# A change to a kernel

A Trainium2 kernel in raw Bass. Each change is traced through the code before it is run; then its result is given, and at the end why.

## The inputs

From the reference program:

~~~python
kernel_name = 'mk_adj_preln_d4_adj_r2_5eb3d2'
~~~

The reference program's inputs, by name, type and shape:

~~~text
x: float32 [64, 128, 64]
adj: float32 [64, 128, 128]
nodemask: bool [64, 128]
L0_gnn_W1: float32 [64, 128]
L0_gnn_b1: float32 [128]
L0_gnn_W2: float32 [128, 64]
L0_gnn_b2: float32 [64]
L1_gnn_att_W: float32 [128, 1]
L1_gnn_att_b: float32 [1]
L2_gnn_W_pre: float32 [128, 64]
L2_gnn_b_pre: float32 [64]
L2_gnn_W_post: float32 [832, 64]
L2_gnn_b_post: float32 [64]
L3_gnn_W0: float32 [64, 128]
L3_gnn_b0: float32 [128]
L3_gnn_W1: float32 [128, 128]
L3_gnn_b1: float32 [128]
L3_gnn_W2: float32 [128, 128]
L3_gnn_b2: float32 [128]
L3_gnn_Wout: float32 [128, 64]
L3_gnn_bout: float32 [64]
~~~

## The kernel

This version passes the check below. Parts that the changes do not touch are left out, as marked.

~~~python
from contextlib import ExitStack
import concourse.bass as bass
from concourse import mybir
ALU = mybir.AluOpType
ACT = mybir.ActivationFunctionType
F32 = mybir.dt.float32
BF16 = mybir.dt.bfloat16
I32 = mybir.dt.int32
U8 = mybir.dt.uint8
AX = mybir.AxisListType.X
SLOTS = 20
RING = 5
QG = 4
# ... lines 14 to 109 left out
class Steps:
    def __init__(self, eng, sem, per=0, turn=0):
        self.eng, self.sem, self.per, self.turn, self.k = eng, sem, per, turn, 0
    def __call__(self, ins):
        ins.then_inc(self.sem, 1)
# ... lines 115 to 132 left out
def build(nc, x, adj, nodemask, W, out, stop=99):
    B, N, C = x.shape
    assert N == 128 and C == 64 and B % SG == 0
    HID = W["L0_gnn_W1"].shape[1]
    QUADS, SORTS = B // QG, B // SG
    with ExitStack() as ctx:
        def sb(name, shape, dt=F32):
            return ctx.enter_context(nc.sbuf_tensor(name, shape, dt))
# ... lines 141 to 151 left out
        POS = sb("POS", [N, B, N], BF16)
        PARTS = sb("PARTS", [N, 3, B, C], BF16)
        identf = sb("identf", [N, N])
        identb = sb("identb", [N, N], BF16)
        offdiag = sb("offdiag", [N, N], BF16)
        upper = sb("upper", [N, N], BF16)
# ... lines 158 to 169 left out
        def take(shape, dt=F32):
            size = 1
            for s in shape[1:]:
                size *= s
            words = size if dt == F32 or dt == I32 else size // 2
            a = used[0]
            used[0] += words
            assert used[0] <= ROOM, used[0]
            piece = room[0:shape[0], a:a + words]
            if dt != F32:
                piece = piece.bitcast(dt)
            names = "abcd"[:len(shape) - 1]
            if len(names) > 1:
                piece = piece.rearrange("p (" + " ".join(names) + ") -> p " + " ".join(names),
                                        **{n: s for n, s in zip(names, shape[1:])})
            return piece
        centred, squared, var_ready, root_ready, mean_ready, h_ready, norm_step = [
            ctx.enter_context(nc.semaphore(n)) for n in ("centred", "squared", "var", "root", "mean", "h", "norm_step")]
        def stage_norm(n, loads=None):
            used[0] = 0
            CH = B // 4
# ... lines 191 to 193 left out
            bc = [N, CH, C]
            with nc.Block() as block:
# ... lines 196 to 200 left out
                def _(pool):
                    with pool.Fori(0, 4) as t:
                        ch = bass.ds(t * CH, CH)
                        pool.wait_ge(mean_ready, t + 5 * n + 2)
                        nc.gpsimd.tensor_tensor(xc[:, ch], X[:, ch], mean[:, ch].unsqueeze(2).broadcast_to(bc),
                                                ALU.add).then_inc(centred, 1)
                @block.scalar
                def _(act):
                    with act.Fori(0, 4) as t:
                        ch = bass.ds(t * CH, CH)
                        act.wait_ge(centred, t + 4 * n + 1)
                        nc.scalar.activation(sq[:, ch], xc[:, ch], ACT.Square).then_inc(squared, 1)
                    act.wait_ge(var_ready, 4 * n + 4)
                    act.wait_ge(mean_ready, 5 * n + 1)
                    nc.scalar.activation(root, var, ACT.Sqrt, bias=eps, scale=1.0 / C).then_inc(root_ready, 1)
                @block.vector
                def _(dve):
# ... lines 218 to 230 left out
                    with dve.Fori(0, 4) as t:
                        ch = bass.ds(t * CH, CH)
                        nc.vector.scalar_tensor_tensor(out=H[:, ch], in0=xc[:, ch], scalar=0.0,
                                                       in1=rstd[:, ch].unsqueeze(2).broadcast_to(bc),
                                                       op0=ALU.max, op1=ALU.mult).then_inc(h_ready, 1)
        def hot_slot(dve, s, r, hot, hot_ready, slot_ready):
# ... lines 237 to 239 left out
            nc.vector.tensor_scalar(hot[k], POS[:, bass.ds(s * SG, SG), :].rearrange("p g i -> p (g i)"), float(r + 1),
                                    None, ALU.is_equal).then_inc(hot_ready[k], 1)
        def gather_slot(pe, s, r, hot, hot_ready, slot_ready, pad, pad_sign, piece):
            k = r % RING
            pe.wait_ge(hot_ready[k], s * (SLOTS // RING) + r // RING + 1)
            nc.tensor.matmul(piece, pad_sign, pad[:, r, bass.ds(s * SG, SG)].unsqueeze(2).broadcast_to([N, SG, C]),
                             start=True, stop=True)
            for g in range(SG):
                for part in range(3):
                    mm = nc.tensor.matmul(piece[:, g, :], hot[k][:, g * N:(g + 1) * N],
                                          PARTS[:, part, bass.ds(s * SG + g, 1), :].rearrange("p a c -> p (a c)"),
                                          start=False, stop=True, skip_group_check=True)
            mm.then_inc(slot_ready[k], 1)
        def absent_slots(eng, step, pad):
# ... lines 254 to 264 stand in the diff
            natT = POS
            rem, rem2, above, keep = [[take([N, QG, N], BF16) for _ in range(2)] for _ in range(4)]
            off_rank, off_count = [[take([N, QG, N]) for _ in range(2)] for _ in range(2)]
            P = [take([N, QG, N], BF16) for _ in range(3)]
            nb, half, cond, up, skip, large, divisor, twice, key = [take([N, B]) for _ in range(9)]
# ... lines 270 to 273 left out
            sq = [take([N, XQ, C]) for _ in range(2)]
            rest, rest2 = [[take([N, QG, C]) for _ in range(2)] for _ in range(2)]
            bc, bq = [N, QG, N], [N, XQ, C]
            adj_in = [sem(f"fr_adj_in{u}") for u in range(A_RING)]
            x_in = [sem(f"fr_x_in{c}") for c in range(CHUNKS)]
            (mask_in, weights_in, made, mask_row, mask_turned, tables, last_ready, nb_ready, col) = [sem("fr_" + n) for n in (
                "mask_in", "weights_in", "made", "mask_row", "mask_turned", "tables", "last_ready", "nb_ready", "col")]
            (turned, at_ready, nat_ready, turned_nat, natT_ready, weighed_nb, ranked, keyed, above_ready, counted, rem_ready, paired,
             P_ready, off_ranked, PT_ready, pos_ready, moved, kept, summed, placed, off_counted, count1_ready, degrees, weighed) = [
                sem("fr_" + n) for n in (
                    "turned", "at_ready", "nat_ready", "turned_nat", "natT_ready", "weighed_nb", "ranked", "keyed", "above_ready", "counted",
                    "rem_ready", "paired", "P_ready", "off_ranked", "PT_ready", "pos_ready", "moved", "kept", "summed", "placed",
# ... lines 286 to 289 left out
            def quad(q):
                return slice(q * QG, q * QG + QG)
            def chunk(c):
                return slice(c * XQ, c * XQ + XQ)
            with ExitStack() as ps:
                swap, rank, kb, rb, both, cum, cs = [ps.enter_context(nc.psum_tensor("fr_" + n, [N, QG, N], F32)) for n in (
                    "swap", "rank", "kb", "rb", "both", "cum", "cs")]
                small = ps.enter_context(nc.psum_tensor("fr_small", [N, 512], F32))
                rc, mT, degree_by_rank, degree = [small[:, a:a + w] for a, w in ((0, QG), (64, B), (128, B), (192, B))]
                turn_bank, turn_nat_bank = (swap, rank), (kb, rb)
                block = ps.enter_context(nc.Block())
                @block.sync
                def _(sp):
                    def load(q):
                        sp.dma_start(A[q % A_RING], adj[quad(q)].rearrange("g i j -> i g j")).then_inc(adj_in[q % A_RING], 16)
# ... lines 305 to 314 left out
                    sp.dma_start(mrow8[0:B, :], nodemask).then_inc(mask_in, 16)
                    for q in range(A_RING, QUADS):
                        sp.wait_ge(turned, q - A_RING + 1)
                        sp.wait_ge(nat_ready, q - A_RING + 1)
                        load(q)
                        if q == A_RING or q == A_RING + 3:
                            load_nodes(2 if q == A_RING else 3)
# ... lines 322 to 329 left out
                def _(pool):
                    G = nc.gpsimd
                    step = Steps(pool, made)
                    step(G.memset(identf[:], 0.0))
                    step(G.memset(onesb[:], 1.0))
                    step.wait()
                    step(G.affine_select(out=identf[:], in_=identf[:], compare_op=ALU.not_equal,
                                         fill=1.0, base=0, pattern=[[-1, N]], channel_multiplier=1))
                    step(G.affine_select(out=offdiag[:], in_=onesb[:], compare_op=ALU.not_equal,
# ... lines 339 to 344 stand in the diff
                    for t, pattern, base, mult in ((number, [[0, 1]], 0, 1), (minus_number, [[0, 1]], 0, -1), (back, [[0, 1]], N - 1, -1),
                                                   (order, [[1, N]], 0, 0), (slot_no[:], [[1, SLOTS]], 0, 0)):
                        step(G.iota(t, pattern=pattern, base=base, channel_multiplier=mult,
                                    allow_small_or_imprecise_dtypes=True))
                    step(G.memset(onesf[:], 1.0))
                    step(G.memset(one, 1.0))
                    step.wait()
                    off = offdiag[:].unsqueeze(1).broadcast_to(bc)
                    def no_self(q):
                        pool.wait_ge(adj_in[q % A_RING], q // A_RING * 16 + 16)
                        G.tensor_tensor(nat[:, quad(q), :], A[q % A_RING], off, ALU.mult).then_inc(nat_ready, 1)
                    def centre(c):
                        pool.wait_ge(nm_mean, c + 1)
                        G.tensor_tensor(xc[:, chunk(c), :], X[:, chunk(c), :], mean[:, chunk(c)].unsqueeze(2).broadcast_to(bq),
                                        ALU.add).then_inc(nm_centred, 1)
                    def without_hi(q):
# ... lines 361 to 364 left out
                        G.tensor_tensor(rest[q % 2], H[:, quad(q), :], PARTS[:, 0, quad(q), :], ALU.subtract).then_inc(nm_r1, 1)
                    def without_mid(q):
# ... lines 367 to 369 left out
                        G.tensor_tensor(rest2[q % 2], rest[q % 2], PARTS[:, 1, quad(q), :], ALU.subtract).then_inc(nm_r2, 1)
                    for q in range(QUADS):
                        no_self(q)
                        if q % 4 == 3:
# ... lines 374 to 382 stand in the diff
                        pe.wait_ge(adj_in[q % A_RING], q // A_RING * 16 + 16)
                        if q >= 2:
                            pe.wait_ge(at_ready, q - 1)
                        for g in range(QG):
                            mm = nc.tensor.transpose(turn_bank[q % 2][:, g, :], A[q % A_RING][:, g, :], identf[:])
                        mm.then_inc(turned, 1)
                    def turn_nat(q):
                        pe.wait_ge(nat_ready, q + 1)
                        if q >= 2:
                            pe.wait_ge(natT_ready, q - 1)
                        for g in range(QG):
                            mm = nc.tensor.matmul(turn_nat_bank[q % 2][:, g, :], nat[:, q * QG + g, :], identb[:], start=True, stop=True)
                        mm.then_inc(turned_nat, 1)
                    def sum_degrees(q):
                        pe.wait_ge(natT_ready, q + 1)
                        for g in range(q * QG, q * QG + QG):
                            mm = nc.tensor.matmul(degree[:, g:g + 1], natT[:, g, :], onesb[:, 0:1], start=True, stop=True)
                        mm.then_inc(weighed_nb, 1)
# ... lines 401 to 408 stand in the diff
                        nc.tensor.matmul(kb[:], times, natT[:, quad(q), :], start=True, stop=False)
                        nc.tensor.matmul(kb[:], onesb[:], last.unsqueeze(1).broadcast_to(bc), start=False, stop=True).then_inc(keyed, 1)
                    def rank_degrees(q):
                        for g in range(QG):
                            mm = nc.tensor.matmul(degree_by_rank[:, q * QG + g:q * QG + g + 1], keep[q % 2][:, g, :], onesb[:, 0:1],
                                                  start=True, stop=True)
                        mm.then_inc(weighed, 1)
# ... lines 416 to 423 stand in the diff
                        for g in range(QG):
                            nc.tensor.matmul(rc[:, g:g + 1], above[q % 2][:, g, :], onesb[:, 0:1], start=True, stop=True)
                        nc.tensor.matmul(rb[:], onesb[:], above[q % 2], start=True, stop=True).then_inc(counted, 1)
# ... lines 427 to 436 left out
                    def move(q):
                        pe.wait_ge(pos_ready, q + 1)
                        pe.wait_ge(P_ready, q + 1)
# ... lines 440 to 445 left out
                    def slots(q):
                        pe.wait_ge(kept, q + 1)
                        if q > 0:
                            pe.wait_ge(placed, q)
# ... lines 450 to 456 stand in the diff
                        if 0 < q <= QUADS:
                            turn_nat(q - 1)
                        if q >= 2:
                            sum_degrees(q - 2)
                    pe.wait_ge(mask_row, 1)
                    nc.tensor.transpose(mT, mrow[0:B, :], identf[0:B, 0:B]).then_inc(mask_turned, 1)
                    pe.wait_ge(last_ready, 1)
                    pe.wait_ge(at_ready, QUADS)
                    pe.wait_ge(natT_ready, QUADS)
# ... lines 466 to 483 stand in the diff
                    def keep_turned(q):
                        act.wait_ge(turned, q + 1)
                        nc.scalar.copy(AT[:, quad(q), :], turn_bank[q % 2][:]).then_inc(at_ready, 1)
                    def keep_turned_nat(q):
                        act.wait_ge(turned_nat, q + 1)
                        nc.scalar.copy(natT[:, quad(q), :], turn_nat_bank[q % 2][:]).then_inc(natT_ready, 1)
                    def keep_moved(q):
                        act.wait_ge(moved, q + 1)
                        if q >= 2:
                            act.wait_ge(summed, q - 1)
                            act.wait_ge(placed, q - 1)
                            act.wait_ge(weighed, q - 1)
                        nc.scalar.copy(keep[q % 2], swap[:]).then_inc(kept, 1)
                    def ranks_back(q):
# ... lines 498 to 506 stand in the diff
                        if q >= 2:
                            act.wait_ge(count1_ready, q - 1)
                        nc.scalar.activation(off_count[q % 2], cs[:], ACT.Square, bias=minus_number).then_inc(off_counted, 1)
                        act.wait_ge(off_counted, q + 1)
                        nc.scalar.activation(COUNT1[:, some].rearrange("n p i e -> n p e i"),
                                             off_count[q % 2].rearrange("n (p e) i -> n p e i", e=2),
                                             ACT.Relu, bias=one, scale=-1.0).then_inc(count1_ready, 1)
                    def square(c):
# ... lines 515 to 517 left out
                        nc.scalar.activation(sq[c % 2], xc[:, chunk(c), :], ACT.Square).then_inc(nm_squared, 1)
                    def take_root(c):
                        act.wait_ge(nm_var, c + 1)
                        nc.scalar.activation(root[:, chunk(c)], var[:, chunk(c)], ACT.Sqrt, bias=eps, scale=1.0 / C).then_inc(nm_root, 1)
                    def hi(q):
                        act.wait_ge(nm_h, q // 4 + 1)
                        nc.scalar.copy(PARTS[:, 0, quad(q), :], H[:, quad(q), :]).then_inc(nm_hi, 1)
                    def mid(q):
                        act.wait_ge(nm_r1, q + 1)
                        nc.scalar.copy(PARTS[:, 1, quad(q), :], rest[q % 2]).then_inc(nm_mid, 1)
                    def lo(q):
# ... lines 529 to 535 stand in the diff
                        if q > 0:
                            keep_turned_nat(q - 1)
                        if q % 4 == 0 and q > 0:
                            square(q // 4 - 1)
# ... lines 540 to 543 left out
                    for t in range(QUADS + 2):
                        if t < QUADS:
                            ranks_back(t)
                        if t >= 2:
                            counts(t - 2)
                        if t < QUADS:
# ... lines 550 to 559 stand in the diff
                    V.memset(eps, LN_EPS).then_inc(tables, 1)
                    def node_sums(c):
                        dve.wait_ge(x_in[c], 16)
                        V.tensor_reduce(total[:, chunk(c)], X[:, chunk(c), :], AX, ALU.add).then_inc(nm_total, 1)
# ... lines 564 to 568 left out
                    def scale(c):
                        dve.wait_ge(nm_root, c + 1)
                        V.reciprocal(rstd[:, chunk(c)], root[:, chunk(c)]).then_inc(nm_rstd, 1)
                        dve.wait_ge(nm_rstd, c + 1)
                        V.scalar_tensor_tensor(out=H[:, chunk(c), :], in0=xc[:, chunk(c), :], scalar=0.0,
# ... lines 574 to 580 stand in the diff
                    step.k = 1
                    step(V.memset(nothing, 0.0))
                    step(V.tensor_scalar(evens, slot_no[:], 2.0, number, ALU.mult, ALU.is_le))
                    step(V.tensor_scalar(PADS, slot_no[:], number, BIG, ALU.is_ge, ALU.mult))
# ... lines 585 to 590 left out
                    for n, (tau, w) in enumerate(TAUS):
                        step(V.tensor_scalar(at, number, tau, -tau, ALU.mult, ALU.add))
# ... lines 593 to 610 left out
                    scale(0)
                    variance(1)
                    variance(2)
                    scale(1)
                    variance(3)
                    scale(2)
                    scale(3)
                    cstep = Steps(dve, col)
# ... lines 619 to 622 left out
                    dve.wait_ge(nb_ready, 2)
                    cstep(V.tensor_scalar(key, nb, float(N), back, ALU.mult, ALU.add))
                    cstep(V.tensor_scalar(half, nb, 0.5, 0.25, ALU.mult, ALU.add))
# ... lines 626 to 638 stand in the diff
                        if q >= 2:
                            dve.wait_ge(counted, q - 1)
# ... lines 641 to 654 stand in the diff
                        if q >= 3:
                            dve.wait_ge(moved, q - 2)
                        V.tensor_tensor(P[q % 3], order.unsqueeze(1).broadcast_to(bc), rc.unsqueeze(2).broadcast_to(bc),
                                        ALU.is_equal).then_inc(P_ready, 1)
                    def neighbours(q):
                        dve.wait_ge(paired, q + 1)
                        V.scalar_tensor_tensor(out=POS[:, quad(q), :], in0=both[:], scalar=0.0, in1=nat[:, quad(q), :],
                                               op0=ALU.is_equal, op1=ALU.mult).then_inc(pos_ready, 1)
                    def place(q):
                        dve.wait_ge(summed, q + 1)
                        V.tensor_tensor(POS[:, quad(q), :], cum[:], keep[q % 2], ALU.mult).then_inc(placed, 1)
                    for t in range(QUADS + 2):
# ... lines 667 to 672 left out
                        if t >= 2:
                            place(t - 2)
                    dve.wait_ge(weighed, QUADS)
                    V.tensor_copy(count[:], degree_by_rank).then_inc(degrees, 1)
        def stage_selection():
# ... lines 678 to 683 left out
            class Turn:
# ... lines 685 to 704 left out
                def lay_out(self):
# ... lines 706 to 709 left out
                    for layer in layers:
                        rows = []
                        for two in twos(layer, home):
                            want_min, want_max = two[0][4:]
                            one, other = [c[0] for c in two], [c[1] for c in two]
# ... lines 715 to 718 left out
                            free += [w for w in one + other if w >= slots and w not in high]
                            for n, c in enumerate(two):
                                home[c[2]], home[c[3]] = low[n] if want_min else None, high[n] if want_max else None
                            rows.append((one, other, low, high))
# ... lines 723 to 744 left out
            with ExitStack() as ps:
# ... lines 746 to 752 left out
                def _(pe):
                    def gather_turn(n):
                        t = turns[n]
                        for h in range(t.chunks):
                            pe.wait_ge(hot_ready, marks_before[n] + (h + 1) * t.chunk)
                            for b in range(t.blocks):
# ... lines 759 to 764 left out
                                nc.tensor.matmul(gat[k][:, 0:t.piece_pairs * t.chunk * t.width], onesb[:],
                                                 nothing.broadcast_to([N, t.piece_pairs * t.chunk * t.width]), start=True, stop=True)
                                for r in range(t.chunk):
                                    slot = h * t.chunk + r
                                    for odd in range(2):
                                        nc.tensor.matmul(to_all[odd * C:odd * C + C, :, r, :], PADS[:, slot:slot + 1].broadcast_to([N, C]),
                                                         COUNT1[:, some_pairs, t.some_ranks, odd],
                                                         start=False, stop=True, skip_group_check=True)
                                for p in range(t.piece_pairs):
                                    for odd in range(2):
# ... lines 775 to 777 left out
                                        for part in range(3):
                                            mm = nc.tensor.matmul(
                                                to, PARTS[:, part, t.s * t.graphs + g, :], marks, start=False, stop=True, skip_group_check=True)
# ... lines 781 to 811 left out
                def _(act):
# ... lines 813 to 823 left out
                    def keep_weights(n):
# ... lines 825 to 827 left out
                        for m in range(t.used):
                            done = orders_before[n] + m
                            act.wait_ge(spread, done + 1)
                            nc.scalar.copy(t.om[:, m, :], omp[done % 2][:, 0:t.cols]).then_inc(kept, 1)
# ... lines 832 to 845 left out
                def _(dve):
                    step = Steps(dve, sorting)
                    def mark(n, r):
                        t = turns[n]
                        nc.vector.tensor_scalar(t.hot[r // t.chunk][:, :, r % t.chunk, :], POS[:, t.some_graphs, t.some_ranks],
                                                float(r + 1), None, ALU.is_equal).then_inc(hot_ready, 1)
# ... lines 852 to 886 left out
        def stage_return():
# ... lines 888 to 893 left out
            with ExitStack() as ps:
# ... lines 895 to 898 left out
                def _(pool):
                    staged.begin(pool)
                    with pool.Fori(0, QUADS // 2) as i:
                        for u in range(2):
# ... lines 903 to 906 left out
                            nc.gpsimd.tensor_copy(p4[u], PT[:, bass.ds(q * QG, QG), :]).then_inc(staged.sem, 1)
# ... lines 908 to 950 left out
        def stage_first():
            nonlocal PT, COUNT1, AGG, WEIGHTS, PADS, nothing
            used[0] = 0
            PT, AGG = take([N, B, N], BF16), take([N, B // 2, N])
            COUNT1 = AGG.rearrange("n p i -> n (p i)").bitcast(BF16).rearrange("n (p i e) -> n p i e", i=N, e=2)
            WEIGHTS = take([N, ORDERS], BF16)
# ... lines 957 to 962 left out
        PT = COUNT1 = AGG = WEIGHTS = PADS = nothing = None
# ... lines 964 to 1114 left out
        def stage_mlp():
# ... lines 1116 to 1123 left out
            with ExitStack() as ps:
# ... lines 1125 to 1173 left out
                def _(act):
                    def lift(s):
# ... lines 1176 to 1178 left out
                        nc.scalar.copy(oT[s % 2], tp[s % 2][:]).then_inc(lifted, 1)
                    def rectify(s):
# ... lines 1181 to 1183 left out
                        nc.scalar.activation(hid[s % 2][:, 0, :], hp[s % 2][:, 0, :], ACT.Relu, bias=b1[:]).then_inc(low_half, 1)
                    def bias(s):
# ... lines 1186 to 1188 left out
                        nc.scalar.activation(yT[s % 2].rearrange("p a n -> p (a n)"), fp[:], ACT.Identity,
                                             bias=b2[:]).then_inc(biased, 1)
# ... lines 1191 to 1219 left out
        def stage_columns():
# ... lines 1221 to 1224 left out
            sd, t1, am, dn, rd, sa, na, rt, zc, zm, lp, lm, at, rz, one = [take([N, B]) for _ in range(15)]
            with nc.Block() as block:
# ... lines 1227 to 1238 left out
                def _(act):
                    nc.scalar.activation(sq, H[:], ACT.Square).then_inc(squared, 1)
# ... lines 1241 to 1243 left out
                    nc.scalar.activation(lp, zm, ACT.Ln, bias=one[:, 0:1]).then_inc(act_done, 1)
                    nc.scalar.activation(lm, zm, ACT.Ln, bias=one[:, 0:1], scale=-1.0).then_inc(act_done, 1)
# ... lines 1246 to 1302 left out
        def stage_pairs():
# ... lines 1304 to 1313 left out
            one, e_scale, last_row = take([N, 1]), take([N, 1]), take([N, N])
            with ExitStack() as ps:
# ... lines 1316 to 1320 left out
                def _(pool):
                    P = nc.gpsimd
                    def scale(q):
                        quad = slice(q * QG, q * QG + QG)
# ... lines 1325 to 1423 left out
                def _(act):
                    A = nc.scalar.activation
                    def roots(q):
# ... lines 1427 to 1430 left out
                        A(m, m, ACT.Exp, scale=-0.5).then_inc(rooted, 1)
                    def copy_columns(q):
# ... lines 1433 to 1435 left out
                        nc.scalar.copy(JT[q % 2][0:JR], tj[0:JR]).then_inc(j_copied, 1)
                        if q >= 2:
                            act.wait_ge(den_formed, q - 1)
                        A(ET[q % 2][0:ER], tj[0:ER], ACT.Copy, scale=e_scale[0:ER, :]).then_inc(e_copied, 1)
# ... lines 1440 to 1442 left out
                        nc.scalar.copy(GT[q % 2][0:GR], tg[0:GR]).then_inc(g_copied, 1)
                    def artanh_logs(q):
# ... lines 1445 to 1447 left out
                        A(a_[q % 2], d_[q % 2], ACT.Ln, bias=one).then_inc(log_plus, 1)
                        A(b_[q % 2], d_[q % 2], ACT.Ln, bias=one, scale=-1.0).then_inc(log_minus, 1)
                    def sigmoid(q):
                        b = b_[q % 2]
                        act.wait_ge(logit_ready, q + 1)
                        A(b, b, ACT.Exp, scale=-1.0).then_inc(exp_ready, 1)
                        act.wait_ge(exp_ready, q + 1)
                        A(b, b, ACT.Ln, bias=one).then_inc(soft_ready, 1)
                        act.wait_ge(soft_ready, q + 1)
                        A(b, b, ACT.Exp, scale=-1.0).then_inc(sig_ready, 1)
# ... lines 1458 to 1518 left out
        def stage_expmap():
            HALF = B // 2
# ... lines 1521 to 1528 left out
            S = SUMS[:, :, 0:C]
            bc = [N, HALF, C]
            def b(c, h):
                return c[:, halves[h]].unsqueeze(2).broadcast_to(bc)
            with nc.Block() as block:
# ... lines 1534 to 1546 left out
                def _(act):
                    for g in range(HALF):
                        ins = nc.scalar.activation(t[:, g, :], S[:, g, :], ACT.Copy, scale=cox[:, g:g + 1])
                    ins.then_inc(scaled, 1)
                    nc.scalar.activation(warm[:, 0:1], coef[:, 0:1], ACT.Sqrt)
                    for h in range(2):
                        act.wait_ge(clipped, h + 1)
                        nc.scalar.activation(a[:, halves[h]], u[:, halves[h]], ACT.Square).then_inc(squared, 1)
# ... lines 1555 to 1636 left out
        def stage_counts():
            kept, summed, placed, degreed, col, logged = [sem("ct_" + n) for n in (
                "kept", "summed", "placed", "degreed", "col", "logged")]
            one, t, amp, att = take([N, 1]), take([N, B]), take([N, B]), take([N, B])
            keepT = [take([N, SG, N], BF16) for _ in range(3)]
            HALF = 4
            with ExitStack() as ps:
                cum = [ps.enter_context(nc.psum_tensor(f"ct_cum{u}", [N, SG, N], F32)) for u in range(2)]
# ... lines 1645 to 1647 left out
                def _(sp):
                    sp.dma_start(bias[:, 0:C], W["L2_gnn_b_pre"].partition_broadcast(N)).then_inc(pna_loaded, 16)
                    sp.dma_start(bias[:, 2 * C:3 * C], W["L2_gnn_b_post"].partition_broadcast(N)).then_inc(pna_loaded, 16)
# ... lines 1651 to 1678 left out
                def _(act):
                    act.wait_ge(col, 2)
                    nc.scalar.activation(t, degree, ACT.Ln, bias=one).then_inc(logged, 1)
                @block.vector
                def _(dve):
# ... lines 1684 to 1689 left out
                    def place(s):
                        dve.wait_ge(kept, s + 1)
                        dve.wait_ge(summed, s + 1)
                        V.tensor_tensor(POS[:, s * SG:s * SG + SG, :], cum[s % 2][:], keepT[s % 3], ALU.mult).then_inc(placed, 1)
# ... lines 1694 to 1716 left out
        def stage_neighbour_terms():
# ... lines 1718 to 1721 left out
            with ExitStack() as ps:
# ... lines 1723 to 1725 left out
                def quad(q):
                    return slice(q * QG, q * QG + QG)
# ... lines 1728 to 1732 left out
                def _(pool):
                    def take_lo(q):
                        pool.wait_ge(mid, q + 1)
                        nc.gpsimd.tensor_tensor(PARTS[:, 2, quad(q), :], ra[q % 2], PARTS[:, 1, quad(q), :], ALU.subtract).then_inc(lo, 1)
# ... lines 1737 to 1770 left out
                def _(act):
                    def lift(q):
# ... lines 1773 to 1775 left out
                        nc.scalar.copy(hT[q % 2], tp[q % 2][:, 0:2, :]).then_inc(lifted, 1)
                    def split(q):
                        act.wait_ge(kept, q + 1)
                        nc.scalar.copy(PARTS[:, 0, quad(q), :], PQ[:, quad(q), C:2 * C]).then_inc(hi, 1)
                        nc.scalar.activation(PQ[:, quad(q), 2 * C:3 * C], PQ[:, quad(q), C:2 * C], ACT.Square)
                    def take_mid(q):
                        act.wait_ge(r1, q + 1)
                        nc.scalar.copy(PARTS[:, 1, quad(q), :], ra[q % 2]).then_inc(mid, 1)
# ... lines 1784 to 1791 left out
                def _(dve):
                    V = nc.vector
                    def keep(q):
                        dve.wait_ge(formed, (q + 1) * QG)
                        V.tensor_tensor(by_parity(PQ[:, quad(q), 0:2 * C]), formed_part(q, 0, 2 * C),
                                        bias[:, 0:2 * C].unsqueeze(1).unsqueeze(1).broadcast_to([N, 2, 2, 2 * C]), ALU.add).then_inc(kept, 1)
                        V.tensor_tensor(by_parity(X[:, quad(q), :]), by_parity(X[:, quad(q), :]), formed_part(q, 2 * C, 3 * C),
                                        ALU.add).then_inc(owned, 1)
                    def rest(q):
# ... lines 1801 to 1804 left out
                        V.tensor_tensor(ra[q % 2], PQ[:, quad(q), C:2 * C], PARTS[:, 0, quad(q), :], ALU.subtract).then_inc(r1, 1)
# ... lines 1806 to 1811 left out
        def stage_extremes():
# ... lines 1813 to 1817 left out
            minus, twice = take([N, N], BF16), take([N, N], BF16)
            most, least = [[take([N, 2, SG, C]) for _ in range(2)] for _ in range(2)]
            with ExitStack() as ps:
# ... lines 1821 to 1859 left out
                def _(dve):
                    V = nc.vector
                    def mark(n):
# ... lines 1863 to 1865 left out
                        for half in range(2):
                            V.tensor_scalar(hot[2 * (n % DEEP) + half], POS[:, s * SG:s * SG + SG, :].rearrange("p g i -> p (g i)"),
                                            float(2 * p + half + 1), None, ALU.is_equal).then_inc(marked, 1)
# ... lines 1869 to 1900 left out
        def stage_pna():
# ... lines 1902 to 1911 left out
            bc = [N, QG, C]
            with ExitStack() as ps:
# ... lines 1914 to 1917 left out
                def quad(q):
                    return slice(q * QG, q * QG + QG)
                @block.gpsimd
                def _(pool):
                    P = nc.gpsimd
                    def share_own(q):
                        if q >= 2:
                            pool.wait_ge(m_turned, q - 1)
                        P.tensor_tensor(M4[q % 2][:, :, 0:C], PQ[:, quad(q), 0:C], share[:, quad(q)].unsqueeze(2).broadcast_to(bc), ALU.mult).then_inc(shared, 1)
                    def lift_extremes(q):
                        P.tensor_tensor(M4[q % 2][:, :, C:2 * C], PQ[:, quad(q), 0:C], MAXQ[:, quad(q), :], ALU.add).then_inc(lifted, 1)
                        P.tensor_tensor(M4[q % 2][:, :, 2 * C:3 * C], PQ[:, quad(q), 0:C], MINQ[:, quad(q), :], ALU.add).then_inc(lifted, 1)
# ... lines 1930 to 1932 left out
                    def add(q):
# ... lines 1934 to 1937 left out
                        P.tensor_tensor(X[:, quad(q), :], o12[q % 2][:, :, 0, :], o4[q % 2], ALU.add).then_inc(added, 1)
# ... lines 1939 to 1984 left out
                def _(act):
                    S = nc.scalar
                    def widen(q):
                        if q >= 2:
                            act.wait_ge(summed, q - 1)
                        S.copy(ATf[q % 2], AT[:, quad(q), :]).then_inc(widened, 1)
                    def square_mean(q):
# ... lines 1992 to 1994 left out
                        S.activation(sq, mq[q % 2][:, :, 0:C], ACT.Square).then_inc(msq, 1)
                    def root(q):
                        act.wait_ge(floored, q + 1)
                        S.activation(M4[q % 2][:, :, 3 * C:4 * C], M4[q % 2][:, :, 3 * C:4 * C], ACT.Sqrt, bias=eps).then_inc(rooted, 1)
                    def copy_aggregates(q):
# ... lines 2000 to 2002 left out
                        for half in range(2):
                            S.copy(MT[q % 2][:, 2 * half:2 * half + 2], mt[:, 2 * half:2 * half + 2]).then_inc(m_copied, 1)
# ... lines 2005 to 2017 left out
                def _(dve):
                    V = nc.vector
                    def scale(q):
# ... lines 2021 to 2023 left out
                        V.tensor_tensor(mq[q % 2], ag[:], rdeg[:, quad(q)].unsqueeze(2).broadcast_to([N, QG, 2 * C]), ALU.mult).then_inc(scaled, 1)
# ... lines 2025 to 2035 left out
                    def finish(q):
# ... lines 2037 to 2041 left out
                        V.tensor_tensor(o4[q % 2], jo[q % 2][:, :, 0, :], X[:, quad(q), :], ALU.add).then_inc(owned, 1)
# ... lines 2043 to 2060 left out
        def stage_gcn():
# ... lines 2062 to 2070 left out
            with ExitStack() as ps:
# ... lines 2072 to 2077 left out
                def quad(q):
                    return slice(q * QG, q * QG + QG)
                @block.sync
                def _(sp):
                    for q in range(QUADS):
                        sp.wait_ge(added, q + 1)
                        sp.dma_start(out[quad(q)].rearrange("g i c -> i g c"), X[:, quad(q), :]).then_inc(stored, 16)
                    sp.wait_ge(stored, QUADS * 16)
                @block.gpsimd
                def _(pool):
                    def widen(q):
                        if q >= 2 * RING_AT:
                            pool.wait_ge(summed[LAYERS - 1], q - 2 * RING_AT + 1)
                        nc.gpsimd.tensor_copy(ATf[q % (2 * RING_AT)], AT[:, quad(q), :]).then_inc(widened, 1)
                    def add(q):
                        pool.wait_ge(masked, q + 1)
                        nc.gpsimd.tensor_tensor(X[:, quad(q), :], X[:, quad(q), :], y2[q % 2], ALU.add).then_inc(added, 1)
# ... lines 2095 to 2160 left out
                def _(act):
                    def lift(q):
# ... lines 2163 to 2165 left out
                        nc.scalar.copy(hT, tp[:, 0:2, :]).then_inc(lifted, 1)
                    def rectify(q, layer):
# ... lines 2168 to 2172 left out
                        nc.scalar.activation(hid[layer], ap[layer][:], ACT.Relu).then_inc(rectified[layer], 1)
# ... lines 2174 to 2180 left out
                def _(dve):
# ... lines 2182 to 2196 left out
                    def out_bias(q):
                        dve.wait_ge(joined, q + 1)
                        V.tensor_tensor(y1[q % 2], op[:, 0:QG, :], bo.unsqueeze(1).broadcast_to([N, QG, C]), ALU.add).then_inc(out_biased, 1)
# ... lines 2200 to 2217 left out
        def stage_aggregation():
# ... lines 2219 to 2222 left out
            wcat, wm, bias = take([N, 3 * C]), take([N, 2, 3, C]), take([N, 3 * C])
# ... lines 2224 to 2279 left out
~~~

## The check

Each version is built for the chip and then run in the instruction-level simulator with its race detector on. The run must end, and the outputs must be finite and agree with the reference within bounds. A version can fail by a data race, a semaphore race, a deadlock, NaN or inf, wrong values, a read of memory that it has not written, or a refusal by the build. The simulator fills memory that was never written with NaN and refuses most reads of bytes that still belong to an earlier tile.

## Change 1, to the kernel above

~~~diff
--- before.py
+++ after.py
@@ -254,11 +254,11 @@
             for r in range(SLOTS):
                 step(eng.tensor_scalar(pad[:, r, :], count[:], float(r), BIG, ALU.is_le, ALU.mult))
         def stage_front():
-            A_RING, XQ = 6, 16
+            A_RING, XQ, MARK = 6, 16, 1024.0
             CHUNKS = B // XQ
             number, back, minus_number, one, eps = [take([N, 1]) for _ in range(5)]
             order, last, times = take([N, N]), take([N, N], BF16), take([N, N], BF16)
-            mrow8, mrow = take([N, N // 4]), take([N, N])
+            mrow8, mrow, marker = take([N, N // 4]), take([N, N]), take([N, N], BF16)
             mrow8 = mrow8.bitcast(U8)
             A = [take([N, QG, N]) for _ in range(A_RING)]
             nat = take([N, B, N], BF16)
@@ -339,6 +339,7 @@
                                          fill=0.0, base=0, pattern=[[-1, N]], channel_multiplier=1))
                     step.wait()
                     step(G.tensor_copy(identb[:], identf[:]))
+                    step(G.tensor_scalar(marker, identf[:], MARK, None, ALU.mult))
                     step(G.affine_select(out=upper[:], in_=onesb[:], compare_op=ALU.is_ge,
                                          fill=0.0, base=0, pattern=[[1, N]], channel_multiplier=-1))
                     step(G.memset(times, float(N)))
@@ -374,9 +375,13 @@
                             centre(q // 4)
                     pool.wait_ge(mask_in, 16)
                     G.tensor_copy(mrow[0:B, :], mrow8[0:B, :]).then_inc(mask_row, 1)
+                    def ranks_one_hot(q):
+                        pool.wait_ge(off_ranked, q + 1)
+                        G.tensor_scalar(PT[:, quad(q), :], off_rank[q % 2], number, None, ALU.is_equal).then_inc(PT_ready, 1)
                     for q in range(QUADS):
                         without_hi(q)
                         without_mid(q)
+                        ranks_one_hot(q)
                 @block.tensor
                 def _(pe):
                     def turn(q):
@@ -401,8 +406,10 @@
                     def rank_and_key(q):
                         if q > 0:
                             pe.wait_ge(rem_ready, q)
+                        nc.tensor.matmul(rank[:], marker, nat[:, quad(q), :], start=True, stop=True)
                         for g in range(QG):
-                            mm = nc.tensor.matmul(rank[:, g, :], natT[:, q * QG + g, :], upper[:], start=True, stop=True)
+                            mm = nc.tensor.matmul(rank[:, g, :], natT[:, q * QG + g, :], upper[:], start=False, stop=True,
+                                                  skip_group_check=True)
                         mm.then_inc(ranked, 1)
                         if q > 0:
                             pe.wait_ge(above_ready, q)
@@ -416,8 +423,8 @@
                     def place(q):
                         if q > 0:
                             pe.wait_ge(P_ready, q)
-                        if q >= 2:
-                            rank_degrees(q - 2)
+                        if q >= 3:
+                            rank_degrees(q - 3)
                         pe.wait_ge(above_ready, q + 1)
                         if q > 0:
                             pe.wait_ge(off_ranked, q)
@@ -450,7 +457,7 @@
                             pe.wait_ge(off_counted, q)
                         nc.tensor.matmul(cum[:], upper[:], keep[q % 2], start=True, stop=True)
                         nc.tensor.matmul(cs[:], onesb[:], keep[q % 2], start=True, stop=True).then_inc(summed, 1)
-                    pe.wait_ge(made, 14)
+                    pe.wait_ge(made, 15)
                     for q in range(QUADS + 2):
                         if q < QUADS:
                             turn(q)
@@ -466,18 +473,19 @@
                     rank_and_key(0)
                     pe.wait_ge(nb_ready, 2)
                     for t in range(QUADS + 2):
+                        if t < QUADS:
+                            place(t)
+                        else:
+                            pe.wait_ge(P_ready, QUADS)
+                            rank_degrees(t - 3)
                         if t >= 2:
                             slots(t - 2)
-                        if t < QUADS:
-                            place(t)
                         if t + 1 < QUADS:
                             rank_and_key(t + 1)
                         if t < QUADS:
                             pair_up(t)
                         if 0 < t <= QUADS:
                             move(t - 1)
-                    pe.wait_ge(P_ready, QUADS)
-                    rank_degrees(QUADS - 2)
                     rank_degrees(QUADS - 1)
                 @block.scalar
                 def _(act):
@@ -498,9 +506,7 @@
                         act.wait_ge(counted, q + 1)
                         if q >= 2:
                             act.wait_ge(PT_ready, q - 1)
-                        nc.scalar.activation(off_rank[q % 2], rb[:], ACT.Square, bias=minus_number).then_inc(off_ranked, 1)
-                        act.wait_ge(off_ranked, q + 1)
-                        nc.scalar.activation(PT[:, quad(q), :], off_rank[q % 2], ACT.Relu, bias=one, scale=-1.0).then_inc(PT_ready, 1)
+                        nc.scalar.copy(off_rank[q % 2], rb[:]).then_inc(off_ranked, 1)
                     def counts(q):
                         some = slice(q * QG // 2, (q + 1) * QG // 2)
                         act.wait_ge(summed, q + 1)
@@ -529,7 +535,7 @@
                         act.wait_ge(nm_r2, q + 1)
                         nc.scalar.copy(PARTS[:, 2, quad(q), :], rest2[q % 2]).then_inc(nm_lo, 1)
                     act.wait_ge(tables, 1)
-                    act.wait_ge(made, 14)
+                    act.wait_ge(made, 15)
                     for q in range(QUADS + 1):
                         if q < QUADS:
                             keep_turned(q)
@@ -550,10 +556,10 @@
                             mid(t)
                         if t + 1 < QUADS:
                             hi(t + 1)
+                        if 0 < t <= QUADS:
+                            keep_moved(t - 1)
                         if t < QUADS:
                             lo(t)
-                        if 0 < t <= QUADS:
-                            keep_moved(t - 1)
                 @block.vector
                 def _(dve):
                     V = nc.vector
@@ -574,7 +580,7 @@
                                                in1=rstd[:, chunk(c)].unsqueeze(2).broadcast_to(bq),
                                                op0=ALU.max, op1=ALU.mult).then_inc(nm_h, 1)
                     node_sums(0)
-                    dve.wait_ge(made, 14)
+                    dve.wait_ge(made, 15)
                     V.tensor_scalar(last, identb[:], back, None, ALU.mult).then_inc(last_ready, 1)
                     node_sums(1)
                     step = Steps(dve, tables)
@@ -626,13 +632,13 @@
                     cstep(V.scalar_tensor_tensor(out=cond, in0=nb, scalar=10.5, in1=mask[:], op0=ALU.is_gt, op1=ALU.mult))
                     cstep.wait()
                     cstep(V.tensor_scalar(up, half, ROUND, None, ALU.add))
-                    cstep(V.tensor_scalar(large, cond, -1000.0, 1000.0, ALU.mult, ALU.add))
+                    cstep(V.tensor_scalar(large, cond, -1000.0, 1000.0 + MARK, ALU.mult, ALU.add))
                     cstep.wait()
                     cstep(V.scalar_tensor_tensor(out=skip, in0=up, scalar=ROUND, in1=cond, op0=ALU.subtract, op1=ALU.mult))
                     cstep.wait()
                     cstep(V.tensor_tensor(divisor, skip, large, ALU.add))
                     cstep.wait()
-                    cstep(V.tensor_scalar(twice, divisor, 2.0, None, ALU.mult))
+                    cstep(V.tensor_scalar(twice, divisor, 2.0, -MARK, ALU.mult, ALU.add))
                     cstep.wait()
                     def compare_keys(q):
                         dve.wait_ge(keyed, q + 1)
@@ -641,14 +647,10 @@
                         V.tensor_tensor(above[q % 2], kb[:], key[:, quad(q)].unsqueeze(2).broadcast_to(bc), ALU.is_lt).then_inc(above_ready, 1)
                     def find_removed(q):
                         dve.wait_ge(ranked, q + 1)
-                        dve.wait_ge(nat_ready, q + 1)
                         if q >= 2:
                             dve.wait_ge(paired, q - 1)
                         for removed, at_count in ((rem, divisor), (rem2, twice)):
-                            for g in range(QG):
-                                n = q * QG + g
-                                ins = V.scalar_tensor_tensor(out=removed[q % 2][:, g, :], in0=rank[:, g, :], scalar=at_count[:, n:n + 1],
-                                                             in1=nat[:, n, :], op0=ALU.is_equal, op1=ALU.mult)
+                            ins = V.tensor_tensor(removed[q % 2], rank[:], at_count[:, quad(q)].unsqueeze(2).broadcast_to(bc), ALU.is_equal)
                         ins.then_inc(rem_ready, 1)
                     def permute(q):
                         dve.wait_ge(counted, q + 1)
~~~

### Trace

1. Hunks in order.
- `stage_front` header: `MARK = 1024.0`, new SBUF tile `marker` [N,N] BF16, 64 words per partition.
- Pool setup: one more `step`, writing `marker` from `identf`; semaphore `made`.
- Pool main loop: new `ranks_one_hot(q)`, which reads `off_rank[q % 2]`, writes `PT` and increments `PT_ready`.
- PE `rank_and_key`: a `marker` matmul opens bank `rank`; the four others become `start=False`.
- PE `place`: `rank_degrees(q - 3)` for q>=3.
- PE, ACT and DVE: `made` 14 becomes 15.
- PE loop: `place(t)` before `slots(t - 2)`, tail altered.
- ACT `ranks_back`: copies `rb` to `off_rank`, no longer writes `PT`.
- ACT loop: `keep_moved(t - 1)` before `lo(t)`.
- DVE: `large` and `twice` constants; `find_removed` becomes two whole-quad compares and loses its `nat_ready` wait.

2. `made`. Before: memset x2 = 2, `affine_select` identf and offdiag = 4, identb 5, upper 6, times 7, five iotas 12, onesf and one 14. With `marker` it is 15, matching all three changed waits. Is `identf` finished when `marker` reads it? `step.wait()` stands after its `affine_select` and before `tensor_copy(identb...)`. F32 input, immediate 1024 and BF16 SBUF output are legal for GpSimd, and 1024 is exact in BF16. Growth is 256 B per partition; `ROOM` is in left-out lines.

3. What does bank `rank` hold? `matmul(rank[:], marker, nat[:, quad(q), :], start=True)` gives 1024·nat[i,g,j] over 4·128 = 512 fp32 columns, exactly one 2 KiB bank. It sets every bit on all four quadrants. The Trainium skill's PSUM page says a matmul without the first flag adds where the bit is set, so each `start=False` matmul over its 128 columns adds the inclusive count. Nothing between them clears the bank: the g matmuls follow directly on PE, which completes matmuls in program order. `ranked` rides on the last one. The largest value, 1024+128, is exact in fp32.

4. Is the bank free? For q=0, PE waits `at_ready, QUADS`, so the ACT reads of `rank` as `turn_bank[1]` are over. For q>0, `pe.wait_ge(rem_ready, q)` precedes the new matmul and covers DVE's last read.

5. Is `nat` written before PE reads it? `turn_nat(q-1)` for 0<q<=QUADS waits `nat_ready` up to QUADS before `rank_and_key(0)`. `marker` is covered by `made, 15`.

6. Arithmetic. With cond=1: `large` = -1000+2024 = 1024, `divisor` = skip+1024, `twice` = 2·skip+2048-1024 = 2·skip+1024. With nat=1 the equality is count = skip or 2·skip, as before. With nat=0 the bank holds at most 128, below 1024. With cond=0: `divisor` = 2024 and `twice` = 3024, above 1152, so nothing matches. The old form multiplied by nat, so for 0/1 adjacency both forms give the same bits. All integers are exact.

7. `find_removed` operands: `rank[:]` is the one PSUM input, and the other is SBUF `at_count[:, quad(q)]` [N,4] broadcast to [N,4,N]. Output is BF16 in SBUF. Legal. `ins` is the `rem2` compare, issued last on a strict FIFO engine, so its increment also covers `rem`. Ring reuse keeps `dve.wait_ge(paired, q - 1)`.

8. The dropped `nat_ready` wait: DVE still reads `nat` in `neighbours(q)`. Does anything order it? `dve.wait_ge(paired, q + 1)` is met by PE's `pair_up(q)`, issued after PE itself waited for `nat_ready` QUADS. The order is transitive through PE. `neighbours` overwrites `POS`, which is `natT`, in quad q; the PE reads of that quad by `rank_and_key(q)` precede `pair_up(q)`.

9. `PT` on Pool. `off_rank` is the broadcast rank in F32; `is_equal` with `number` (partition index) gives one where rank equals partition, identical to relu(1-(rank-number)²) for integers. RAW: `pool.wait_ge(off_ranked, q + 1)`. WAR: `ranks_back(2)` waits `PT_ready` 1, so Pool's read of slot 0 is over; q=3 waits 2. `off_ranked` still marks the end of ACT's `rb` read, which `place(q)` waits for. GpSimd touches no PSUM here.

10. Can Pool and ACT block each other? ACT at t: `ranks_back(t)`, `counts(t-2)`, `mid(t)`, `hi(t+1)`, `keep_moved(t-1)`, `lo(t)`. `mid(t)` needs Pool `without_hi(t)`, which now sits behind `ranks_one_hot(t-1)`; that needs `off_ranked` t, given in ACT iteration t-1. `ranks_back(t)` needs `ranks_one_hot(t-2)`, which needs `mid(t-2)`. Both point backwards. Even if left-out lines of `move` wait for `PT_ready` t, `ranks_one_hot(t-1)` needs only `mid(t-1)` and earlier work.

11. `rank_degrees` coverage: `place` calls 0 to QUADS-4; t=QUADS gives QUADS-3, t=QUADS+1 gives QUADS-2, and the tail gives QUADS-1. Each once, QUADS `weighed` in all. Is `keep` ready? `rank_degrees(0)` is in `place(3)`; `slots(0)` at t=2 already waited `kept` 1. At t=QUADS+1, `slots(QUADS-2)` ran at t=QUADS; the tail follows `slots(QUADS-1)`. Overwrite: `keep_moved(2)` waits `weighed` 1, which rises in `place(3)`, before `move(2)` in the same PE iteration. The last, `keep_moved(QUADS-1)`, needs QUADS-2, reached at t=QUADS. No cycle.

12. Bank `small`: could `rank_degrees` collide with DVE's read of `rc`? `place(q)` waits `P_ready, q` first; the late branch waits `P_ready, QUADS`. Every DVE reader of `rc` has ended. Clearing bits leaves stored degree columns intact.

13. Swapped PE order: `place(t)` needs `above_ready` t+1, `P_ready` t and `off_ranked` t. DVE's `place(t-2)` waits `summed` t-1 at the end of its iteration t, so its earlier work does not need `slots(t-2)`, as far as the printed part shows; the loop's other calls are in lines 667 to 672, left out. ACT takes `ranks_back(t)` (needs `counted` t+1) before `counts(t-2)` (needs `summed` t-1), the same order as PE now gives. `slots(t-2)` needs `kept` t-1 from ACT iteration t-1, and still precedes `move(t-1)`, which rewrites `swap`.

14. `keep_moved(t-1)` before `lo(t)`: it waits `moved` t, `summed`, `placed` and `weighed` t-2, none of which needs `lo(t)`. Pool's `without_mid(t)` needs `mid(t)`, issued earlier. That chain closes.

15. Weighing. The riskiest new access is DVE's unguarded `nat` read in `neighbours`, closed by `dve.wait_ge(paired, q + 1)` with PE's earlier `nat_ready` waits. Next is accumulation onto `marker` in `rank`, closed by `start=True` over the full bank. Remaining doubt lies in left-out DVE loop lines and `ROOM`. The forecast is a pass.

Verdict before the run: it passes the check (chance of passing: 89 in 100).

### Result

The version passed the check.

## Why change 1 passed

A near version deadlocked:

~~~text
DeadlockException: Deadlock detected!
simulate(): machine quiescent with 8 timeline(s) still parked — deadlock:
  Core 0: PE waits for ACT, ACT waits for PE.
  The program has branches, so an instruction said to be still to come may never run.
  Core 0: PE is stuck at I-1436 (EventSemaphore, just before kernel.py:458): fr_kept (Sem143) is 15 and must be >= 16. ACT I-1826 (TensorCopy, kernel.py:503) would add 1, but ACT is stuck at it.
  Core 0: ACT is stuck at I-1826 (TensorCopy, kernel.py:503): fr_weighed (Sem149) is 13 and must be >= 14. PE I-1443 (Matmult, kernel.py:420) would add 1, but comes 6 instructions after I-1436, where PE is stuck; 2 more instructions would add to it.
[cut]
~~~

From that version to this one:

~~~diff
--- before.py
+++ after.py
@@ -476,4 +476,7 @@
                         if t < QUADS:
                             place(t)
+                        else:
+                            pe.wait_ge(P_ready, QUADS)
+                            rank_degrees(t - 3)
                         if t >= 2:
                             slots(t - 2)
@@ -484,7 +487,5 @@
                         if 0 < t <= QUADS:
                             move(t - 1)
-                    pe.wait_ge(P_ready, QUADS)
-                    for q in range(QUADS - 3, QUADS):
-                        rank_degrees(q)
+                    rank_degrees(QUADS - 1)
                 @block.scalar
                 def _(act):
~~~

The easiest place to break was the drain of `rank_degrees`. The message puts `QUADS` at 16: `slots(15)` waits `kept` 16. For t<16, `place(t)` runs `rank_degrees(q - 3)`, which covers quads 0 to 12, so `weighed` reaches 13. ACT's `keep_moved(15)` has `act.wait_ge(weighed, q - 1)`, that is 14, before the copy that would raise `kept` to 16. PE needs that 16 for `slots(15)` at t=17.

The near version ran no `rank_degrees` at t=16 or 17 and left quads 13, 14 and 15 to a loop after `slots(15)`. Its run shows the cycle exactly. PE at I-1436 sees `fr_kept` 15 and needs 16. ACT at I-1826 sees `fr_weighed` 13 and needs 14. The matmul that would add 1, I-1443, stands behind PE's own wait, and 2 more would follow it, matching the three tail calls.

In this version `else: pe.wait_ge(P_ready, QUADS)` and `rank_degrees(t - 3)` run quad 13 at t=16, before `slots(14)`. `weighed` becomes 14, ACT copies, and `kept` becomes 16. Quad 14 follows at t=17 and the tail call does quad 15: 16 in all. The rule comes from the code and the message: an in-order queue cannot pass a wait whose increment depends on its own later instruction.

On a chip. No chip run of this version is shown, and a pass in the simulator leaves that open.

The trace in hindsight. The forecast was right. Step 11 decided it: it counted the `rank_degrees` calls through the tail and found that `keep_moved(QUADS-1)` needs `QUADS-2`, "reached at t=QUADS". With `QUADS` 16 that is 13 + 1 = 14, the very value the near run lacked. The recounts of `made` (15), the `divisor` and `twice` constants, and the `ranks_back` and `PT_ready` waits also hold. The pass settles, for the simulator, the `ROOM` doubt of step 2 and the left-out loop lines behind steps 10 and 13. Step 13 rested on the left-out DVE calls, and step 10 allowed for an unseen wait in `move`.

To carry over. When a software-pipelined step is delayed by one more iteration, recount the drain: for each last-trip wait on another engine, check that the increments it needs are issued before this queue's own wait on that engine.
